# Two top-1 expert layers around rotary multi-head attention, with residuals

A Trainium2 kernel in raw Bass, and a series of changes to it. Each change is traced through the code, then its result is given.

The kernel applies a layer norm, a router and a top-1 expert layer, then attention over 16 sequences of 256 tokens, then a second expert layer. Each engine runs its own program, and numbered semaphores order them. Attention takes 64 groups of four heads in a software pipeline. In step `n` Pool splits queries and keys of group `n + 3` into high and low parts in `HiLo`, the tensor engine transposes and multiplies them, the vector engine takes row maxima, the scalar engine evaluates the exponentials, and the output of an earlier group is normalised and projected. PSUM bank 7 is shared in turn by the transposed maxima, the transposed values, the transposed `Yn` and the projection, and counts such as `yn_ready`, `ynT_ready` and `x_attn` hand it over.

## The inputs

The reference program's inputs, by name, type and shape:

~~~text
L0_attn_x: float32 [16, 256, 128]
L0_attn_wq: float32 [128, 128]
L0_attn_wk: float32 [128, 128]
L0_attn_wv: float32 [128, 128]
L0_attn_wproj: float32 [128, 128]
L0_attn_g_rms: float32 [8]
L0_ffn_Wr: float32 [8, 128]
L0_ffn_br: float32 [8]
L0_ffn_W1: float32 [8, 512, 128]
L0_ffn_b1: float32 [8, 512]
L0_ffn_W2: float32 [8, 128, 512]
L0_ffn_b2: float32 [8, 128]
~~~

## The kernel

This version passes the check below.

~~~python
import concourse.bass as bass
from concourse import mybir
from contextlib import ExitStack
import numpy as np
P = 128
SEQ_TILES = 2
N_SEQ = 16
N_TILES = N_SEQ * SEQ_TILES
T = SEQ_TILES * P
N_HEAD = 16
HD = P // N_HEAD
N_EXP = 8
D_FF = 512
FC = D_FF // P
EPS = 1e-5
S_TILES = N_TILES + N_EXP - 1
CH = 4
N_CHUNK = N_TILES // CH
GH = 4
N_GRP = N_HEAD // GH
SPLIT = 3 * HD
def program(nc, x, wqkvT, wpT, g_rms, wrT, br, w1T, b1, w2T, b2,
            ident, before, ones, expert_rank, tile_start, rope_cos, rope_sin, out):
    F32, F32R, I32 = mybir.dt.float32, mybir.dt.float32r, mybir.dt.int32
    ALU, ACT, AX = mybir.AluOpType, mybir.ActivationFunctionType, mybir.AxisListType.X
    ds = bass.ds
    sorted_x = nc.dram_tensor("sorted_x", [S_TILES * P, P], F32).ap()
    sorted_y = nc.dram_tensor("sorted_y", [S_TILES * P, P], F32).ap()
    x_tiles = x.rearrange("(j p) d -> p j d", p=P)
    out_tiles = out.rearrange("(j p) d -> p j d", p=P)
    sorted_x_tiles = sorted_x.rearrange("(t p) d -> p t d", p=P)
    sorted_y_tiles = sorted_y.rearrange("(t p) d -> p t d", p=P)
    ctx = ExitStack()
    with ctx:
        def sb(name, shape, dt=F32):
            return ctx.enter_context(nc.sbuf_tensor(name, shape, dt))
        def pb(name, shape=(P, 512), dt=F32):
            return ctx.enter_context(nc.psum_tensor(name, list(shape), dt))
        def sem(name):
            return ctx.enter_context(nc.semaphore(name))
        X = sb("X", [P, N_TILES, P])
        XN = sb("XN", [P, N_TILES, P])
        W1 = sb("W1", [P, N_EXP * D_FF])
        W2 = sb("W2", [P, N_EXP * D_FF])
        B1 = sb("B1", [P, N_EXP * D_FF])
        B2 = sb("B2", [P, N_EXP * P])
        Wqkv = sb("Wqkv", [P, 3 * P])
        Wp = sb("Wp", [P, P])
        Wr = sb("Wr", [P, N_EXP])
        Br = sb("Br", [P, N_EXP])
        I = sb("I", [P, P])
        Before = sb("Before", [P, P])
        Ones = sb("Ones", [P, P])
        Rank = sb("Rank", [P, N_EXP])
        Start = sb("Start", [1, S_TILES])
        G8 = sb("G8", [P, HD])
        Cos = sb("Cos", [P, SEQ_TILES, HD])
        Sin = sb("Sin", [P, SEQ_TILES, HD])
        RopeA = sb("RopeA", [P, SEQ_TILES, 2, HD])
        RopeB = sb("RopeB", [P, SEQ_TILES, 2, HD])
        St = sb("St", [P, N_TILES, 6])
        Mean = sb("Mean", [P, N_TILES])
        Dm = sb("Dm", [P, N_TILES])
        Var = sb("Var", [P, N_TILES])
        Std = sb("Std", [P, N_TILES])
        Rstd = sb("Rstd", [P, N_TILES])
        XnT = sb("XnT", [P, 2, CH * P])
        Lg = sb("Lg", [P, N_TILES, N_EXP])
        Hot = sb("Hot", [P, N_TILES, N_EXP])
        Seen = sb("Seen", [P, N_TILES, N_EXP])
        Mx = sb("Mx", [P, N_TILES])
        OneCol = sb("OneCol", [P, N_TILES])
        Base = sb("Base", [P, N_EXP])
        Pad = sb("Pad", [P, N_EXP])
        PadI = sb("PadI", [P, N_EXP], I32)
        End = sb("End", [P, N_EXP])
        SlotF = sb("SlotF", [P, N_TILES])
        SlotI = sb("SlotI", [P, N_TILES], I32)
        ExpC = sb("ExpC", [1, S_TILES, N_EXP])
        ExpF = sb("ExpF", [1, S_TILES])
        ExpI = sb("ExpI", [1, S_TILES], I32)
        Xs = sb("Xs", [P, 3, P])
        XsT = sb("XsT", [P, 3, P])
        Hs = sb("Hs", [P, 3, D_FF])
        HsT = sb("HsT", [P, 3, D_FF])
        Ys = sb("Ys", [P, 3, P])
        Qk = sb("Qk", [P, N_TILES, 2, P])
        V = sb("V", [P, N_TILES, P])
        Vg = sb("Vg", [P, N_GRP, SEQ_TILES, GH, 32])
        Sq = sb("Sq", [P, 2, SEQ_TILES, 2 * P])
        Ss = sb("Ss", [P, 2, SEQ_TILES * 2 * N_HEAD])
        Rr = sb("Rr", [P, 2, SEQ_TILES * 2 * N_HEAD])
        Nrm = sb("Nrm", [P, 2, SEQ_TILES, 2, P])
        Rot = sb("Rot", [P, 2, SEQ_TILES, 2, P])
        HiLo = sb("HiLo", [P, 2, SEQ_TILES, 2, GH, 4, HD], F32R)
        Zero = sb("Zero", [P, HD])
        Group = sb("Group", [P, 2, SEQ_TILES, 2, GH, HD])
        QkT = sb("QkT", [P, N_GRP, 2, T], F32R)
        Smax = sb("Smax", [P, N_GRP, GH, SEQ_TILES])
        Nmax = sb("Nmax", [P, N_GRP, SEQ_TILES, GH])
        NmaxT = sb("NmaxT", [GH, N_GRP, T], F32R)
        Pt = XN[:].rearrange("p (a h c x) d -> p a h c (x d)", a=2, h=GH, c=2)
        YuT = sb("YuT", [P, 2, T])
        Rden = sb("Rden", [P, SEQ_TILES, GH])
        Yn = sb("Yn", [P, SEQ_TILES, P])
        YnT = sb("YnT", [P, T])
        PS = pb("PS", [P, 8, 512])
        x_in = sem("x_in")
        route_in = sem("route_in")
        w_in = sem("w_in")
        pad_in = sem("pad_in")
        step_done = sem("step_done")
        stats_done = sem("stats_done")
        ss_sum = sem("ss_sum")
        rms_ready = sem("rms_ready")
        rotA_ready = sem("rotA_ready")
        tables_ready = sem("tables_ready")
        vg_ready = sem("vg_ready")
        ln_var = sem("ln_var")
        ln_std = sem("ln_std")
        xn_ready = sem("xn_ready")
        xnT_ps = sem("xnT_ps")
        xnT_ready = sem("xnT_ready")
        logits_ps = sem("logits_ps")
        totals_ready = sem("totals_ready")
        counts_ps = sem("counts_ps")
        slots_ready = sem("slots_ready")
        scattered = sem("scattered")
        xs_in = [sem(f"xs_in{u}") for u in range(3)]
        xsT_ps = sem("xsT_ps")
        xsT_ready = sem("xsT_ready")
        h_ps = sem("h_ps")
        h_ready = sem("h_ready")
        hT_ps = sem("hT_ps")
        hT_ready = sem("hT_ready")
        y_ps = sem("y_ps")
        y_ready = sem("y_ready")
        y_out = [sem(f"y_out{u}") for u in range(3)]
        gathered = [sem(f"gathered{c}") for c in range(N_CHUNK)]
        x_done = sem("x_done")
        stored = sem("stored")
        qkv_ps = sem("qkv_ps")
        sq_ready = sem("sq_ready")
        v_ready = sem("v_ready")
        ss_ready = sem("ss_ready")
        rms_std = sem("rms_std")
        nrm_ready = sem("nrm_ready")
        rotB_ready = sem("rotB_ready")
        qk_ready = sem("qk_ready")
        group_ready = sem("group_ready")
        hi_ready = sem("hi_ready")
        hilo_ready = sem("hilo_ready")
        qkT_ps = sem("qkT_ps")
        qkT_ready = sem("qkT_ready")
        max_in = [sem(f"max_in{g}") for g in range(N_GRP)]
        smax_ps = sem("smax_ps")
        smax_ready = sem("smax_ready")
        nmax_ready = sem("nmax_ready")
        nmaxT_ps = sem("nmaxT_ps")
        nmaxT_ready = sem("nmaxT_ready")
        score_ps = sem("score_ps")
        exp_ready = sem("exp_ready")
        yu_ps = sem("yu_ps")
        yu_ready = sem("yu_ready")
        yb_ps = sem("yb_ps")
        rden_ready = sem("rden_ready")
        yn_ready = sem("yn_ready")
        ynT_ps = sem("ynT_ps")
        ynT_ready = sem("ynT_ready")
        proj_ps = sem("proj_ps")
        x_attn = sem("x_attn")
        const_done = sem("const_done")
        block = ctx.enter_context(nc.Block())
        N_ALL = N_SEQ * N_GRP
        def after(n, first):
            return not (isinstance(n, int) and n < first)
        def attention(eng, step):
            def static(n):
                return lambda d: [(n + d, (n + d) % N_GRP, (n + d) // N_GRP)] if 0 <= n + d < N_ALL else []
            for n in range(-3, N_ALL + 4):
                step(static(n))
        N_STEP = S_TILES // 3
        @block.sync
        def _(sp):
            for c in range(4):
                a, b = c * N_TILES // 4, (c + 1) * N_TILES // 4
                sp.dma_start(X[:, a:b, :], x_tiles[:, a:b, :]).then_inc(x_in, 16)
            for dst, src in ((I, ident), (Wr, wrT), (Br, br.partition_broadcast(P)),
                             (Before, before), (Ones, ones), (Rank, expert_rank),
                             (Start, tile_start)):
                sp.dma_start(dst[:], src).then_inc(route_in, 16)
            for dst, src in ((W1, w1T), (W2, w2T), (B1, b1.partition_broadcast(P)),
                             (B2, b2.partition_broadcast(P)), (Wqkv, wqkvT), (Wp, wpT),
                             (G8, g_rms.partition_broadcast(P)), (Cos, rope_cos), (Sin, rope_sin)):
                sp.dma_start(dst[:], src).then_inc(w_in, 16)
            def experts(k):
                if k == 0:
                    sp.wait_ge(pad_in, 32)
                sp.wait_ge(scattered, 16 * N_TILES * (k + 1))
                def load(t, u, wait=True):
                    if wait:
                        sp.wait_ge(xsT_ps, k * S_TILES + t - 2)
                    sp.dma_start(Xs[:, u, :], sorted_x_tiles[:, ds(t, 1), :].squeeze(1)).then_inc(xs_in[u], 16)
                def store(t, u):
                    sp.wait_ge(y_ready, k * S_TILES + t + 1)
                    sp.dma_start(sorted_y_tiles[:, ds(t, 1), :].squeeze(1), Ys[:, u, :]).then_inc(y_out[u], 16)
                for u in range(3):
                    load(u, u, wait=False)
                with sp.Fori(1, N_STEP) as i:
                    for u in range(3):
                        load(3 * i + u, u)
                        store(3 * i + (u - 3), u)
                for u in range(3):
                    store(S_TILES - 3 + u, u)
            experts(0)
            def step(at):
                for m, g, b in at(2):
                    sp.wait_ge(nmaxT_ready, m + 1)
                    sp.dma_start(QkT[SPLIT:P:32, g, 0, :].bitcast(F32), NmaxT[:, g, :].bitcast(F32)).then_inc(max_in[g], 16)
            attention(sp, step)
            experts(1)
            for c in range(N_CHUNK):
                sp.wait_ge(x_done, N_CHUNK + c + 1)
                sp.dma_start(out_tiles[:, CH * c:CH * c + CH, :], X[:, CH * c:CH * c + CH, :]).then_inc(stored, 16)
            sp.wait_ge(stored, 16 * N_CHUNK)
        @block.gpsimd
        def _(pool):
            pool.dma_start(sorted_x[0:N_TILES * P, :], x).then_inc(pad_in, 16)
            pool.dma_start(sorted_x[N_TILES * P:S_TILES * P, :], x[0:(S_TILES - N_TILES) * P, :]).then_inc(pad_in, 16)
            nc.gpsimd.memset(HiLo[:, :, :, :, :, 3, :].bitcast(F32), 0.0).then_inc(const_done, 1)
            nc.gpsimd.memset(Vg[:], 0.0).then_inc(const_done, 1)
            pool.wait_ge(const_done, 2)
            nc.gpsimd.memset(Vg[:, :, :, :, HD:HD + 1], 1.0).then_inc(const_done, 1)
            nc.gpsimd.memset(HiLo[:, :, :, 1, :, 3, 0:1].bitcast(F32), 1.0).then_inc(const_done, 1)
            nc.gpsimd.memset(Zero[:], 0.0).then_inc(const_done, 1)
            pool.wait_ge(const_done, 5)
            def scatter(k):
                pool.wait_ge(slots_ready, k + 1)
                if k == 0:
                    pool.wait_ge(pad_in, 32)
                pool.wait_ge(xn_ready, [N_CHUNK, 3 * N_CHUNK][k])
                for j in range(N_TILES):
                    pool.indirect_dma_start(
                        sorted_x, bass.IndirectOffsetOnAxis(ap=SlotI[:, j:j + 1], axis=0),
                        XN[:, j, :], None).then_inc(scattered, 16)
            def gather(k):
                for u in range(3):
                    pool.wait_ge(y_out[u], 16 * N_STEP * (k + 1))
                for j in range(N_TILES):
                    pool.indirect_dma_start(
                        XN[:, j, :], None, sorted_y,
                        bass.IndirectOffsetOnAxis(ap=SlotI[:, j:j + 1], axis=0)).then_inc(gathered[j // CH], 16)
            scatter(0)
            pool.wait_ge(scattered, 16 * N_TILES)
            gather(0)
            pool.wait_ge(tables_ready, 1)
            with pool.Fori(0, N_SEQ // 2) as i:
                for par in range(2):
                    b = 2 * i + par
                    pool.wait_ge(nrm_ready, b + 1)
                    rot = Rot[:, par].rearrange("p t q (h s d) -> p (t q) h s d", s=2, d=HD // 2)
                    nrm = Nrm[:, par].rearrange("p t q (h s d) -> p (t q) h s d", s=2, d=HD // 2)
                    tab = RopeB[:].rearrange("p t q (s d) -> p (t q) s d", s=2)
                    for s in range(2):
                        last = nc.gpsimd.tensor_tensor(
                            rot[:, :, :, s, :], nrm[:, :, :, 1 - s, :],
                            tab[:, :, s, :].unsqueeze(2).to_broadcast([P, 2 * SEQ_TILES, N_HEAD, HD // 2]), ALU.mult)
                    last.then_inc(rotB_ready, 1)
            pool.wait_ge(qk_ready, N_SEQ)
            pool.wait_ge(v_ready, N_SEQ)
            def split(m, g, b):
                hl, src = HiLo[:, g % 2], Group[:, g % 2]
                wide = [P, SEQ_TILES, GH, HD]
                nc.gpsimd.tensor_copy(src, Qk[:, ds(SEQ_TILES * b, SEQ_TILES), :, GH * HD * g:GH * HD * (g + 1)]
                                      .rearrange("p t q (h d) -> p t q h d", d=HD)).then_inc(group_ready, 1)
                pool.wait_ge(group_ready, m + 1)
                if after(m, 2):
                    pool.wait_ge(qkT_ps, 2 * m - 2)
                for qk, hi in ((0, 0), (0, 2), (1, 0), (1, 1)):
                    last = nc.gpsimd.tensor_tensor(hl[:, :, qk, :, hi, :], src[:, :, qk],
                                                   Zero[:].unsqueeze(1).unsqueeze(1).to_broadcast(wide), ALU.add)
                last.then_inc(hi_ready, 1)
                if after(m, 1):
                    pool.wait_ge(hilo_ready, m)
                if after(m, 7):
                    pool.wait_ge(yu_ps, m - 6)
                pool.wait_ge(hi_ready, m + 1)
                for qk, lo in ((0, 1), (1, 2)):
                    last = nc.gpsimd.tensor_tensor(hl[:, :, qk, :, lo, :], src[:, :, qk],
                                                   hl[:, :, qk, :, 0, :].bitcast(F32), ALU.subtract)
                last.then_inc(hilo_ready, 1)
            def v_group(n, g, b):
                if isinstance(n, int) and n >= 4:
                    pool.wait_ge(yu_ps, n - 3)
                nc.gpsimd.tensor_copy(Vg[:, g, :, :, 0:HD],
                                      V[:, ds(SEQ_TILES * b, SEQ_TILES), GH * HD * g:GH * HD * (g + 1)]
                                      .rearrange("p t (h d) -> p t h d", d=HD)).then_inc(vg_ready, 1)
            def step(at):
                for m in at(3):
                    split(*m)
                for n in at(0):
                    v_group(*n)
            attention(pool, step)
            scatter(1)
            pool.wait_ge(scattered, 32 * N_TILES)
            gather(1)
        @block.tensor
        def _(pe):
            pe.wait_ge(route_in, 16 * 7)
            def transpose_chunk(c, base):
                n = base + c
                pe.wait_ge(xn_ready, n + 1)
                if n >= 2:
                    pe.wait_ge(xnT_ready, n - 1)
                for u in range(CH):
                    last = nc.tensor.transpose(PS[:, c % 2, u * P:(u + 1) * P], XN[:, CH * c + u, :], I[:])
                last.then_inc(xnT_ps, 1)
            def route(k):
                base = 2 * N_CHUNK * k
                for c in range(N_CHUNK + 1):
                    if c < N_CHUNK:
                        transpose_chunk(c, base)
                    if c >= 1:
                        pe.wait_ge(xnT_ready, base + c)
                        for u in range(CH):
                            j = CH * (c - 1) + u
                            last = nc.tensor.matmul(PS[:, 2, j * N_EXP:(j + 1) * N_EXP],
                                                    XnT[:, (c - 1) % 2, u * P:(u + 1) * P], Wr[:],
                                                    start=True, stop=True)
                        last.then_inc(logits_ps, 1)
                pe.wait_ge(totals_ready, k + 1)
                tot = Seen[:, N_TILES - 1, :]
                nc.tensor.matmul(PS[:, 3, 0:N_EXP], Before[:], tot, start=True, stop=True)
                nc.tensor.matmul(PS[:, 3, N_EXP:2 * N_EXP], Ones[:], tot, start=True, stop=True).then_inc(counts_ps, 1)
            def experts(k):
                K0 = k * S_TILES
                def x_transpose(t, u, third):
                    pe.wait_ge(xs_in[u], 16 * (k * N_STEP + 1) + 16 * third)
                    if later(t, 1):
                        pe.wait_ge(xsT_ready, K0 + t)
                    nc.tensor.transpose(PS[:, 0, 0:P], Xs[:, u, :], I[:]).then_inc(xsT_ps, 1)
                def up(t, u):
                    e = pe.value_load(ExpI[0:1, ds(t, 1)], min_val=0, max_val=N_EXP - 1)
                    pe.wait_ge(xsT_ready, K0 + t + 1)
                    if later(t, 3):
                        pe.wait_ge(h_ready, K0 + t - 2)
                    nc.tensor.matmul(PS[:, 1 + u, :], XsT[:, u, :], W1[:, ds(e * D_FF, D_FF)],
                                     start=True, stop=True).then_inc(h_ps, 1)
                def h_transpose(t, u):
                    pe.wait_ge(h_ready, K0 + t + 1)
                    if later(t, 3):
                        pe.wait_ge(hT_ready, K0 + t - 2)
                    for c in range(FC):
                        last = nc.tensor.transpose(PS[:, 4 + u, c * P:(c + 1) * P],
                                                   Hs[:, u, c * P:(c + 1) * P], I[:])
                    last.then_inc(hT_ps, 1)
                def down(t, u):
                    e = pe.value_load(ExpI[0:1, ds(t, 1)], min_val=0, max_val=N_EXP - 1)
                    pe.wait_ge(hT_ready, K0 + t + 1)
                    if later(t, 1):
                        pe.wait_ge(y_ready, K0 + t)
                    for c in range(FC):
                        last = nc.tensor.matmul(PS[:, 7, 0:P], HsT[:, u, c * P:(c + 1) * P],
                                                W2[:, ds(e * D_FF + c * P, P)], start=(c == 0), stop=(c == FC - 1))
                    last.then_inc(y_ps, 1)
                def later(t, lag):
                    return not (isinstance(t, int) and K0 + t < lag)
                if k == 0:
                    pe.wait_ge(w_in, 16 * 9)
                pe.wait_ge(slots_ready, k + 1)
                def step(s, u, third, static):
                    if not static or 0 <= s - 1 < S_TILES:
                        up(s - 1, (u - 1) % 3)
                    if not static or 0 <= s - 3 < S_TILES:
                        down(s - 3, u)
                    if not static or 0 <= s - 2 < S_TILES:
                        h_transpose(s - 2, (u - 2) % 3)
                    if not static or s < S_TILES:
                        x_transpose(s, u, third)
                for s in range(6):
                    step(s, s % 3, s // 3, True)
                with pe.Fori(2, N_STEP) as i:
                    for u in range(3):
                        step(3 * i + u, u, i, False)
                for s in range(S_TILES, S_TILES + 3):
                    step(s, s % 3, 0, True)
            route(0)
            experts(0)
            for c in range(N_CHUNK + 1):
                if c < N_CHUNK:
                    transpose_chunk(c, N_CHUNK)
                if c >= 1:
                    pe.wait_ge(xnT_ready, N_CHUNK + c)
                    for half in range(2):
                        b = 2 * (c - 1) + half
                        if b >= 2:
                            pe.wait_ge(nrm_ready, b - 1)
                            pe.wait_ge(v_ready, b - 1)
                        for tt in range(SEQ_TILES):
                            u = SEQ_TILES * half + tt
                            last = nc.tensor.matmul(PS[:, 2 + u, 0:3 * P],
                                                    XnT[:, (c - 1) % 2, u * P:(u + 1) * P], Wqkv[:],
                                                    start=True, stop=True)
                        last.then_inc(qkv_ps, 1)
            def qk_transpose(m, g, b):
                pe.wait_ge(hilo_ready, m + 1)
                for qk in range(2):
                    if after(m, 1):
                        pe.wait_ge(smax_ready, 4 * m - 1 + qk)
                    elif qk == 0:
                        pe.wait_ge(xnT_ready, 2 * N_CHUNK)
                    for tt in range(SEQ_TILES):
                        v = HiLo[:, g % 2, tt, qk].bitcast(F32).rearrange("p h s d -> p (h s d)")
                        last = nc.tensor.transpose(PS[:, qk, tt * P:(tt + 1) * P], v, I[:])
                    last.then_inc(qkT_ps, 1)
            def max_scores(m, g, b, h):
                if h == 0:
                    pe.wait_ge(qkT_ready, 2 * m + 2)
                if h >= 2:
                    pe.wait_ge(smax_ready, 4 * m + h - 1)
                rows = slice(32 * h, 32 * h + SPLIT)
                for tt in range(SEQ_TILES):
                    last = nc.tensor.matmul(PS[:, h % 2, tt * T:(tt + 1) * T], QkT[rows, g, 0, tt * P:(tt + 1) * P],
                                            QkT[rows, g, 1, :], start=True, stop=True)
                last.then_inc(smax_ps, 1)
            def max_transpose(m, g, b):
                pe.wait_ge(nmax_ready, m + 1)
                if g in (2, 3):
                    if after(m, 5):
                        pe.wait_ge(yn_ready, m - 4)
                elif g == 0:
                    if after(b, 2):
                        pe.wait_ge(ynT_ready, b - 1)
                elif after(b, 2):
                    pe.wait_ge(x_attn, b - 1)
                for tt in range(SEQ_TILES):
                    last = nc.tensor.transpose(PS[0:GH, 7, tt * P:(tt + 1) * P], Nmax[:, g, tt, :], I[:])
                last.then_inc(nmaxT_ps, 1)
            def scores(n, g, b, pair):
                if pair == 0:
                    pe.wait_ge(max_in[g], 16 * b + 16)
                if after(n, 1):
                    pe.wait_ge(exp_ready, 2 * n + pair - 1)
                for c in range(SEQ_TILES):
                    for h in (2 * pair, 2 * pair + 1):
                        rows = slice(32 * h, 32 * h + SPLIT + 1)
                        last = nc.tensor.matmul(PS[:, 2 + h, c * T:(c + 1) * T], QkT[rows, g, 1, c * P:(c + 1) * P],
                                                QkT[rows, g, 0, :], start=True, stop=True)
                last.then_inc(score_ps, 1)
            def values(n, g, b):
                pe.wait_ge(exp_ready, 2 * n + 2)
                pe.wait_ge(vg_ready, n + 1)
                if after(n, 1):
                    pe.wait_ge(yu_ready, n)
                for c in range(SEQ_TILES):
                    for h in range(GH):
                        last = nc.tensor.matmul(PS[32 * h:32 * h + 32, 6, 0:T], Vg[:, g, c, h, :],
                                                Pt[:, g % 2, h, c, :], start=(c == 0), stop=(c == SEQ_TILES - 1))
                last.then_inc(yu_ps, 1)
            def y_transpose(n, g, b):
                pe.wait_ge(yu_ready, n + 1)
                if not isinstance(n, int) or n + 4 < N_ALL:
                    pe.wait_ge(nmaxT_ready, n + 5)
                elif g == 0:
                    pe.wait_ge(ynT_ready, b)
                elif g == 1:
                    pe.wait_ge(x_attn, b)
                else:
                    pe.wait_ge(yn_ready, n)
                for tt in range(SEQ_TILES):
                    last = nc.tensor.transpose(PS[:, 7, tt * P:(tt + 1) * P], YuT[:, g % 2, tt * P:(tt + 1) * P], I[:])
                last.then_inc(yb_ps, 1)
            def yn_transpose(b):
                pe.wait_ge(yn_ready, 4 * b + 4)
                for tt in range(SEQ_TILES):
                    last = nc.tensor.transpose(PS[:, 7, tt * P:(tt + 1) * P], Yn[:, tt, :], I[:])
                last.then_inc(ynT_ps, 1)
            def project(n, b):
                pe.wait_ge(ynT_ready, b + 1)
                if not isinstance(n, int) or n - 3 < N_SEQ * N_GRP:
                    pe.wait_ge(yn_ready, n - 2)
                for tt in range(SEQ_TILES):
                    last = nc.tensor.matmul(PS[:, 7, tt * P:(tt + 1) * P], YnT[:, tt * P:(tt + 1) * P], Wp[:],
                                            start=True, stop=True)
                last.then_inc(proj_ps, 1)
            def step(at):
                for m in at(3):
                    qk_transpose(*m)
                for n in at(0):
                    scores(*n, 0)
                    scores(*n, 1)
                for m in at(3):
                    max_scores(*m, 0)
                    max_scores(*m, 1)
                for n in at(-1):
                    values(*n)
                for m in at(3):
                    max_scores(*m, 2)
                    max_scores(*m, 3)
                for n, g, b in at(-3):
                    if g == 3:
                        yn_transpose(b)
                for n, g, b in at(-4):
                    if g == 3:
                        project(n + 4, b)
                for m in at(2):
                    max_transpose(*m)
                for n in at(-2):
                    y_transpose(*n)
            attention(pe, step)
            route(1)
            experts(1)
        @block.scalar
        def _(act):
            def copy(dst, src):
                return nc.scalar.activation(dst, src, ACT.Copy)
            def normalise_and_transpose(f):
                act.wait_ge(ln_var, f + 1)
                nc.scalar.activation(Std[:], Var[:], ACT.Sqrt).then_inc(ln_std, 1)
                for c in range(N_CHUNK):
                    n = f * N_CHUNK + c
                    act.wait_ge(xnT_ps, n + 1)
                    if c >= 2:
                        if f == 1:
                            act.wait_ge(qkv_ps, 2 * (c - 1))
                        else:
                            act.wait_ge(logits_ps, (f // 2) * N_CHUNK + c - 1)
                    copy(XnT[:, c % 2, :], PS[:, c % 2, :]).then_inc(xnT_ready, 1)
                    if f == 1:
                        for b in (2 * c - 2, 2 * c - 1):
                            if b >= 0:
                                squares(b)
                            if b >= 1:
                                deviation(b - 1)
                if f == 1:
                    for b in (N_SEQ - 2, N_SEQ - 1):
                        squares(b)
                        deviation(b - 1)
                    deviation(N_SEQ - 1)
            def squares(b):
                act.wait_ge(qkv_ps, b + 1)
                if b >= 2:
                    act.wait_ge(ss_sum, b - 1)
                src = PS[:, 2 + 2 * (b % 2):4 + 2 * (b % 2), :]
                nc.scalar.activation(Sq[:, b % 2], src[:, :, 0:2 * P], ACT.Square).then_inc(sq_ready, 1)
                copy(V[:, SEQ_TILES * b:SEQ_TILES * b + SEQ_TILES, :], src[:, :, 2 * P:3 * P]).then_inc(v_ready, 1)
            def deviation(b):
                act.wait_ge(ss_ready, b + 1)
                nc.scalar.activation(Rr[:, b % 2], Ss[:, b % 2], ACT.Sqrt).then_inc(rms_std, 1)
            def experts(k):
                K0 = k * S_TILES
                def later(t, lag):
                    return not (isinstance(t, int) and K0 + t < lag)
                def x_evacuate(t, u):
                    act.wait_ge(xsT_ps, K0 + t + 1)
                    if later(t, 3):
                        act.wait_ge(h_ps, K0 + t - 2)
                    copy(XsT[:, u, :], PS[:, 0, 0:P]).then_inc(xsT_ready, 1)
                def relu(t, u):
                    act.wait_ge(hT_ps, K0 + t + 1)
                    if later(t, 3):
                        act.wait_ge(y_ps, K0 + t - 2)
                    nc.scalar.activation(HsT[:, u, :], PS[:, 4 + u, :], ACT.Relu).then_inc(hT_ready, 1)
                def step(s, u, static):
                    if not static or 0 <= s - 2 < S_TILES:
                        relu(s - 2, (u - 2) % 3)
                    if not static or s < S_TILES:
                        x_evacuate(s, u)
                for s in range(6):
                    step(s, s % 3, True)
                with act.Fori(2, N_STEP) as i:
                    for u in range(3):
                        step(3 * i + u, u, False)
                for s in range(S_TILES, S_TILES + 2):
                    step(s, s % 3, True)
            normalise_and_transpose(0)
            experts(0)
            normalise_and_transpose(1)
            def step(at):
                for m, g, b in at(3):
                    for qk in range(2):
                        act.wait_ge(qkT_ps, 2 * m + 1 + qk)
                        if qk == 0 and after(m, 4):
                            act.wait_ge(score_ps, 2 * (m - 3))
                        copy(QkT[:, g, qk, :], PS[:, qk, 0:T]).then_inc(qkT_ready, 1)
                for n, g, b in at(0):
                    for pair in range(2):
                        act.wait_ge(score_ps, 2 * n + pair + 1)
                        if pair == 0 and after(n, 2):
                            act.wait_ge(yu_ps, n - 1)
                        nc.scalar.activation(Pt[:, g % 2, 2 * pair:2 * pair + 2, :, :].rearrange("p h c t -> p (h c t)"),
                                             PS[:, 2 + 2 * pair:4 + 2 * pair, :].rearrange("p h t -> p (h t)"),
                                             ACT.Exp).then_inc(exp_ready, 1)
                for n, g, b in at(-1):
                    act.wait_ge(yu_ps, n + 1)
                    if after(n, 2):
                        act.wait_ge(yb_ps, n - 1)
                    copy(YuT[:, g % 2, :], PS[:, 6, 0:T]).then_inc(yu_ready, 1)
                for n, g, b in at(-3):
                    if g == 3:
                        act.wait_ge(ynT_ps, b + 1)
                        if after(b, 1):
                            act.wait_ge(proj_ps, b)
                        copy(YnT[:], PS[:, 7, 0:T]).then_inc(ynT_ready, 1)
                for m, g, b in at(2):
                    act.wait_ge(nmaxT_ps, m + 1)
                    nc.scalar.activation(NmaxT[:, g, :], PS[0:GH, 7, 0:T], ACT.Copy, bias=1.0).then_inc(nmaxT_ready, 1)
            attention(act, step)
            normalise_and_transpose(2)
            experts(1)
        @block.vector
        def _(dve):
            def link(ins):
                links[0] += 1
                ins.then_inc(step_done, 1)
                dve.wait_ge(step_done, links[0])
            links = [0]
            tt_, ts_ = nc.vector.tensor_tensor, nc.vector.tensor_scalar
            def layernorm(f):
                with dve.Fori(0, N_CHUNK) as c:
                    for u in range(CH):
                        last = nc.vector.bn_stats(St[:, ds(CH * c + u, 1), :].squeeze(1), X[:, ds(CH * c + u, 1), :].squeeze(1))
                    last.then_inc(stats_done, 1)
                dve.wait_ge(stats_done, N_CHUNK * (f + 1))
                tt_(Mean[:], St[:, :, 1], St[:, :, 4], ALU.add)
                tt_(Dm[:], St[:, :, 1], St[:, :, 4], ALU.subtract)
                link(tt_(Var[:], St[:, :, 2], St[:, :, 5], ALU.add))
                ts_(Mean[:], Mean[:], 0.5, None, ALU.mult)
                link(tt_(Dm[:], Dm[:], Dm[:], ALU.mult))
                link(nc.vector.scalar_tensor_tensor(out=Var[:], in0=Dm[:], scalar=P / 4.0, in1=Var[:],
                                                    op0=ALU.mult, op1=ALU.add))
                ts_(Var[:], Var[:], 1.0 / P, EPS, ALU.mult, ALU.add).then_inc(ln_var, 1)
                dve.wait_ge(ln_std, f + 1)
                link(nc.vector.reciprocal(Rstd[:], Std[:]))
                with dve.Fori(0, N_CHUNK) as c:
                    for u in range(CH):
                        j = ds(CH * c + u, 1)
                        last = ts_(XN[:, j, :].squeeze(1), X[:, j, :].squeeze(1), Mean[:, j], Rstd[:, j],
                                   ALU.subtract, ALU.mult)
                    last.then_inc(xn_ready, 1)
            def route(k):
                shape = [P, N_TILES, N_EXP]
                over_tiles = lambda a: a.unsqueeze(1).to_broadcast(shape)
                over_experts = lambda a: a.unsqueeze(2).to_broadcast(shape)
                dve.wait_ge(logits_ps, N_CHUNK * (k + 1))
                logits = PS[:, 2, 0:N_TILES * N_EXP].rearrange("p (j e) -> p j e", e=N_EXP)
                link(tt_(Lg[:], logits, over_tiles(Br[:]), ALU.add))
                link(nc.vector.tensor_reduce(Mx[:], Lg[:], AX, ALU.max))
                link(tt_(Hot[:], Lg[:], over_experts(Mx[:]), ALU.is_ge))
                link(tt_(Lg[:], Hot[:], over_tiles(Rank[:]), ALU.mult))
                link(nc.vector.tensor_reduce(Mx[:], Lg[:], AX, ALU.max))
                link(tt_(Hot[:], over_tiles(Rank[:]), over_experts(Mx[:]), ALU.is_equal))
                for e in range(N_EXP):
                    last = nc.vector.tensor_tensor_scan(Seen[:, :, e], OneCol[:], Hot[:, :, e], 0.0, ALU.mult, ALU.add)
                last.then_inc(totals_ready, 1)
                dve.wait_ge(counts_ps, k + 1)
                link(ts_(PadI[:], PS[:, 3, N_EXP:2 * N_EXP], float(P - 1), None, ALU.add))
                shift = P.bit_length() - 1
                link(ts_(PadI[:], PadI[:], shift, shift, ALU.logical_shift_right, ALU.logical_shift_left))
                link(nc.vector.tensor_copy(Pad[:], PadI[:]))
                link(nc.vector.tensor_tensor_scan(End[:], OneCol[:, 0:N_EXP], Pad[:], 0.0, ALU.mult, ALU.add))
                link(tt_(Base[:], End[:], Pad[:], ALU.subtract))
                link(tt_(Base[:], Base[:], PS[:, 3, 0:N_EXP], ALU.add))
                link(tt_(Seen[:], Seen[:], over_tiles(Base[:]), ALU.add))
                link(tt_(Seen[:], Seen[:], Hot[:], ALU.mult))
                link(nc.vector.tensor_reduce(SlotF[:], Seen[:], AX, ALU.add))
                ts_(SlotI[:], SlotF[:], -1.0, None, ALU.add)
                shape_t = [1, S_TILES, N_EXP]
                link(tt_(ExpC[:], End[0:1, :].unsqueeze(1).to_broadcast(shape_t),
                         Start[:].unsqueeze(2).to_broadcast(shape_t), ALU.is_le))
                link(nc.vector.tensor_reduce(ExpF[:], ExpC[:], AX, ALU.add))
                ts_(ExpI[:], ExpF[:], float(N_EXP - 1), None, ALU.min).then_inc(slots_ready, 1)
            def experts(k):
                K0 = k * S_TILES
                def later(t, lag):
                    return not (isinstance(t, int) and K0 + t < lag)
                def hidden(t, u):
                    e = dve.value_load(ExpI[0:1, ds(t, 1)], min_val=0, max_val=N_EXP - 1)
                    dve.wait_ge(h_ps, K0 + t + 1)
                    if later(t, 3):
                        dve.wait_ge(hT_ps, K0 + t - 2)
                    tt_(Hs[:, u, :], PS[:, 1 + u, :], B1[:, ds(e * D_FF, D_FF)], ALU.add).then_inc(h_ready, 1)
                def output(t, u, third):
                    e = dve.value_load(ExpI[0:1, ds(t, 1)], min_val=0, max_val=N_EXP - 1)
                    dve.wait_ge(y_ps, K0 + t + 1)
                    if later(t, 3):
                        dve.wait_ge(y_out[u], 16 * (k * N_STEP) + 16 * third)
                    tt_(Ys[:, u, :], PS[:, 7, 0:P], B2[:, ds(e * P, P)], ALU.add).then_inc(y_ready, 1)
                def step(s, u, third, static):
                    if not static or 0 <= s - 1 < S_TILES:
                        hidden(s - 1, (u - 1) % 3)
                    if not static or 0 <= s - 3 < S_TILES:
                        output(s - 3, u, third)
                if k == 0:
                    dve.wait_ge(w_in, 16 * 9)
                dve.wait_ge(slots_ready, k + 1)
                for s in range(3):
                    step(s, s, 0, True)
                for u in range(3):
                    step(3 + u, u, 0, True)
                with dve.Fori(2, N_STEP) as i:
                    for u in range(3):
                        step(3 * i + u, u, i - 1, False)
                for s in range(S_TILES, S_TILES + 3):
                    step(s, s % 3, N_STEP - 1, True)
            def residual(k):
                for c in range(N_CHUNK):
                    dve.wait_ge(gathered[c], 16 * CH * (k + 1))
                    xs = X[:, CH * c:CH * (c + 1), :]
                    nc.vector.scalar_tensor_tensor(out=xs, in0=XN[:, CH * c:CH * (c + 1), :], scalar=0.5, in1=xs,
                                                   op0=ALU.mult, op1=ALU.add).then_inc(x_done, 1)
            link(nc.vector.memset(OneCol[:], 1.0))
            dve.wait_ge(x_in, 16 * 4)
            layernorm(0)
            dve.wait_ge(route_in, 16 * 7)
            route(0)
            experts(0)
            half = HD // 2
            for qk in range(2):
                scale = HD ** -0.5 if qk == 0 else 1.0
                for a, c in ((0, half), (half, 0)):
                    wide = [P, SEQ_TILES, half]
                    g_same = G8[:, a:a + half].unsqueeze(1).to_broadcast(wide)
                    g_swap = G8[:, c:c + half].unsqueeze(1).to_broadcast(wide)
                    nc.vector.scalar_tensor_tensor(out=RopeA[:, :, qk, a:a + half], in0=Cos[:, :, a:a + half],
                                                   scalar=scale, in1=g_same, op0=ALU.mult, op1=ALU.mult)
                    last = nc.vector.scalar_tensor_tensor(out=RopeB[:, :, qk, a:a + half], in0=Sin[:, :, a:a + half],
                                                          scalar=scale, in1=g_swap, op0=ALU.mult, op1=ALU.mult)
            last.then_inc(tables_ready, 1)
            dve.wait_ge(tables_ready, 1)
            residual(0)
            dve.wait_ge(x_done, N_CHUNK)
            layernorm(1)
            def sums(b, par):
                dve.wait_ge(sq_ready, b + 1)
                if not (isinstance(b, int) and b < 2):
                    dve.wait_ge(rms_std, b - 1)
                nc.vector.tensor_reduce(Ss[:, par], Sq[:, par].rearrange("p t (n d) -> p (t n) d", d=HD),
                                        AX, ALU.add).then_inc(ss_sum, 1)
                dve.wait_ge(ss_sum, b + 1)
                ts_(Ss[:, par], Ss[:, par], 1.0 / HD, EPS, ALU.mult, ALU.add).then_inc(ss_ready, 1)
            def normalise(b, par):
                dve.wait_ge(rms_std, b + 1)
                nc.vector.reciprocal(Rr[:, par], Rr[:, par]).then_inc(rms_ready, 1)
                dve.wait_ge(rms_ready, b + 1)
                if not (isinstance(b, int) and b < 2):
                    dve.wait_ge(rotB_ready, b - 1)
                for tt in range(SEQ_TILES):
                    n = 2 * N_HEAD
                    last = tt_(Nrm[:, par, tt].rearrange("p q (h d) -> p (q h) d", d=HD),
                               PS[:, 2 + 2 * par + tt, 0:2 * P].rearrange("p (n d) -> p n d", d=HD),
                               Rr[:, par, n * tt:n * tt + n].unsqueeze(2).to_broadcast([P, n, HD]), ALU.mult)
                last.then_inc(nrm_ready, 1)
            def rotate(b, par):
                dst = Qk[:, ds(SEQ_TILES * b, SEQ_TILES)].rearrange("p t q (h d) -> p (t q) h d", d=HD)
                dve.wait_ge(nrm_ready, b + 1)
                tt_(dst, Nrm[:, par].rearrange("p t q (h d) -> p (t q) h d", d=HD),
                    RopeA[:].rearrange("p t q d -> p (t q) d").unsqueeze(2).to_broadcast([P, 2 * SEQ_TILES, N_HEAD, HD]),
                    ALU.mult).then_inc(rotA_ready, 1)
                dve.wait_ge(rotA_ready, b + 1)
                dve.wait_ge(rotB_ready, b + 1)
                tt_(Qk[:, ds(SEQ_TILES * b, SEQ_TILES)], Qk[:, ds(SEQ_TILES * b, SEQ_TILES)], Rot[:, par],
                    ALU.add).then_inc(qk_ready, 1)
            def qk_step(s, par, static):
                if not static or s < N_SEQ:
                    sums(s, par)
                if not static or 0 <= s - 1 < N_SEQ:
                    normalise(s - 1, 1 - par)
                if not static or 0 <= s - 2 < N_SEQ:
                    rotate(s - 2, par)
            for s in range(2):
                qk_step(s, s, True)
            with dve.Fori(1, N_SEQ // 2) as i:
                for par in range(2):
                    qk_step(2 * i + par, par, False)
            for s in range(N_SEQ, N_SEQ + 2):
                qk_step(s, s % 2, True)
            def step(at):
                for m, g, b in at(3):
                    for h in range(GH):
                        dve.wait_ge(smax_ps, 4 * m + h + 1)
                        nc.vector.tensor_reduce(Smax[:, g, h, :], PS[:, h % 2, :].rearrange("p (t s) -> p t s", s=T),
                                                AX, ALU.max).then_inc(smax_ready, 1)
                    dve.wait_ge(smax_ready, 4 * m + 4)
                    if after(m, 4):
                        dve.wait_ge(nmaxT_ps, m - 3)
                    ts_(Nmax[:, g].rearrange("p t h -> p h t"), Smax[:, g], 1.0, -1.0, ALU.add, ALU.mult)\
                        .then_inc(nmax_ready, 1)
                for n, g, b in at(-4):
                    if g == 3:
                        dve.wait_ge(proj_ps, b + 1)
                        xs = X[:, ds(SEQ_TILES * b, SEQ_TILES), :]
                        tt_(xs, PS[:, 7, 0:T].rearrange("p (t d) -> p t d", d=P), xs, ALU.add).then_inc(x_attn, 1)
                for n, g, b in at(-2):
                    dve.wait_ge(yb_ps, n + 1)
                    yb = PS[:, 7, 0:T].rearrange("p (t h r) -> p t h r", t=SEQ_TILES, r=32)
                    nc.vector.reciprocal(Rden[:], yb[:, :, :, HD]).then_inc(rden_ready, 1)
                    dve.wait_ge(rden_ready, n + 1)
                    if g == 0 and after(b, 1):
                        dve.wait_ge(ynT_ps, b)
                    tt_(Yn[:, :, GH * HD * g:GH * HD * (g + 1)].rearrange("p t (h d) -> p t h d", d=HD),
                        yb[:, :, :, 0:HD], Rden[:].unsqueeze(3).to_broadcast([P, SEQ_TILES, GH, HD]),
                        ALU.mult).then_inc(yn_ready, 1)
            attention(dve, step)
            dve.wait_ge(x_attn, N_SEQ)
            layernorm(2)
            route(1)
            experts(1)
            residual(1)
def kernel(**inputs):
    import concourse.bacc as bacc
    from concourse.bass_utils import run_bass_kernel_spmd
    def lay(a):
        return np.ascontiguousarray(a)
    a = {n.replace("L0_attn_", "").replace("L0_ffn_", ""): np.asarray(v) for n, v in inputs.items()}
    inv_freq = (1.0 / np.float32(10000.0) ** (np.arange(0, HD, 2, dtype=np.float32) / np.float32(HD))).astype(np.float32)
    freqs = np.outer(np.arange(T, dtype=np.float32), inv_freq).astype(np.float32)
    def bf16(v):
        import ml_dtypes
        return v.astype(ml_dtypes.bfloat16).astype(np.float32).reshape(SEQ_TILES, P, HD // 2).transpose(1, 0, 2)
    cos, sin = bf16(np.cos(freqs)), bf16(np.sin(freqs))
    row = np.arange(P)
    arrays = {
        "x": lay(a["x"].reshape(N_TILES * P, P)),
        "wqkvT": lay(np.concatenate([a["wq"].T, a["wk"].T, a["wv"].T], 1)),
        "wpT": lay(a["wproj"].T),
        "g_rms": lay(a["g_rms"]),
        "wrT": lay(a["Wr"].T),
        "br": lay(a["br"]),
        "w1T": lay(a["W1"].transpose(2, 0, 1).reshape(P, N_EXP * D_FF)),
        "b1": lay(a["b1"].reshape(N_EXP * D_FF)),
        "w2T": lay(a["W2"].reshape(N_EXP, P, FC, P).transpose(3, 0, 2, 1).reshape(P, N_EXP * D_FF)),
        "b2": lay(a["b2"].reshape(N_EXP * P)),
        "ident": np.eye(P, dtype=np.float32),
        "before": (row[:, None] < row[None, :]).astype(np.float32),
        "ones": np.ones((P, P), np.float32),
        "expert_rank": np.tile(N_EXP - np.arange(N_EXP, dtype=np.float32), (P, 1)),
        "tile_start": (P * np.arange(S_TILES, dtype=np.float32))[None, :],
        "rope_cos": lay(np.concatenate([cos, cos], -1)),
        "rope_sin": lay(np.concatenate([sin, -sin], -1)),
    }
    nc = bacc.Bacc("TRN2", target_bir_lowering=False, num_devices=1)
    args = [nc.dram_tensor(n, v.shape, mybir.dt.from_np(v.dtype), kind="ExternalInput").ap() for n, v in arrays.items()]
    out = nc.dram_tensor("out", (N_TILES * P, P), mybir.dt.float32, kind="ExternalOutput").ap()
    program(nc, *args, out)
    r = run_bass_kernel_spmd(nc, [arrays], core_ids=[0])
    return r.results[0]["out"].reshape(N_SEQ, T, P)
~~~

## The check

Each version is built for the chip and then run in the instruction-level simulator with its race detector on. The run must end, and the outputs must be finite and agree with the reference within bounds. A version can fail by a data race (a PSUM bank conflict among them), a semaphore race, a deadlock, NaN or inf, wrong values, a read of memory that it has not written, or a refusal by the build. The simulator fills memory that was never written with NaN and refuses most reads of bytes that still belong to an earlier tile.

## Change 1, to the kernel above

This one passes the check and is taken as given; some later changes start from it.

~~~diff
--- before.py
+++ after.py
@@ -19,6 +19,12 @@
 GH = 4
 N_GRP = N_HEAD // GH
 SPLIT = 3 * HD
+class Count:
+    def __init__(self, sem):
+        self.sem, self.n = sem, 0
+    def signal(self, ins):
+        ins.then_inc(self.sem, 1)
+        self.n = self.n + 1
 def program(nc, x, wqkvT, wpT, g_rms, wrT, br, w1T, b1, w2T, b2,
             ident, before, ones, expert_rank, tile_start, rope_cos, rope_sin, out):
     F32, F32R, I32 = mybir.dt.float32, mybir.dt.float32r, mybir.dt.int32
~~~

## Change 2, to the kernel above

~~~diff
--- before.py
+++ after.py
@@ -694,15 +694,8 @@
                 if k == 0:
                     dve.wait_ge(w_in, 16 * 9)
                 dve.wait_ge(slots_ready, k + 1)
-                for s in range(3):
-                    step(s, s, 0, True)
-                for u in range(3):
-                    step(3 + u, u, 0, True)
-                with dve.Fori(2, N_STEP) as i:
-                    for u in range(3):
-                        step(3 * i + u, u, i - 1, False)
-                for s in range(S_TILES, S_TILES + 3):
-                    step(s, s % 3, N_STEP - 1, True)
+                for s in range(S_TILES + 3):
+                    step(s, s % 3, max(s // 3 - 1, 0), True)
             def residual(k):
                 for c in range(N_CHUNK):
                     dve.wait_ge(gathered[c], 16 * CH * (k + 1))
@@ -776,8 +769,8 @@
             for s in range(N_SEQ, N_SEQ + 2):
                 qk_step(s, s % 2, True)
             def step(at):
-                for m, g, b in at(3):
-                    for h in range(GH):
+                def maxima(m, g, heads):
+                    for h in heads:
                         dve.wait_ge(smax_ps, 4 * m + h + 1)
                         nc.vector.tensor_reduce(Smax[:, g, h, :], PS[:, h % 2, :].rearrange("p (t s) -> p t s", s=T),
                                                 AX, ALU.max).then_inc(smax_ready, 1)
@@ -789,8 +782,10 @@
                 for n, g, b in at(-4):
                     if g == 3:
                         dve.wait_ge(proj_ps, b + 1)
-                        xs = X[:, ds(SEQ_TILES * b, SEQ_TILES), :]
+                        xs = X[:, SEQ_TILES * b:SEQ_TILES * (b + 1), :]
                         tt_(xs, PS[:, 7, 0:T].rearrange("p (t d) -> p t d", d=P), xs, ALU.add).then_inc(x_attn, 1)
+                for m, g, b in at(3):
+                    maxima(m, g, (0, 1))
                 for n, g, b in at(-2):
                     dve.wait_ge(yb_ps, n + 1)
                     yb = PS[:, 7, 0:T].rearrange("p (t h r) -> p t h r", t=SEQ_TILES, r=32)
@@ -801,6 +796,13 @@
                     tt_(Yn[:, :, GH * HD * g:GH * HD * (g + 1)].rearrange("p t (h d) -> p t h d", d=HD),
                         yb[:, :, :, 0:HD], Rden[:].unsqueeze(3).to_broadcast([P, SEQ_TILES, GH, HD]),
                         ALU.mult).then_inc(yn_ready, 1)
+                for m, g, b in at(3):
+                    maxima(m, g, (2, 3))
+                    dve.wait_ge(smax_ready, 4 * m + 4)
+                    if after(m, 4):
+                        dve.wait_ge(nmaxT_ps, m - 3)
+                    ts_(Nmax[:, g].rearrange("p t h -> p h t"), Smax[:, g], 1.0, -1.0, ALU.add, ALU.mult)\
+                        .then_inc(nmax_ready, 1)
             attention(dve, step)
             dve.wait_ge(x_attn, N_SEQ)
             layernorm(2)
~~~

On the vector engine the change unrolls the expert loop, moves the attention residual add ahead of the score maxima, and splits those into two `maxima` calls around the `Yn` work. Two things are to be checked: whether each `maxima` call waits only for `smax_ready` counts already signalled by then, and whether `project` can signal `proj_ps` before the vector engine reduces that step's heads.

After its `for h in heads` loop, `maxima` still runs `dve.wait_ge(smax_ready, 4 * m + 4)` and the `ts_` into `Nmax`. Only the vector engine's `tensor_reduce` signals `smax_ready`, once per head. At `n = -3` the call `maxima(m, g, (0, 1))` with `m = 0` signals 1 and 2, then waits for 4. Heads 2 and 3 belong to `maxima(m, g, (2, 3))`, which stands behind that wait on the same engine, so the count stays at 2.

The tensor engine finishes `max_scores` for heads 2 and 3, which need counts 1 and 2, and stops in `qk_transpose` for `m = 1`, which needs 3. `nmax_ready` stays 0, no `NmaxT` is made, and the sync engine waits for `nmaxT_ready` 1 without end.

In the tensor step `project` stands after `max_scores(*m, 2)`. At `n = 7` that head, of `m = 10`, needs `smax_ready` 41, while the vector engine would hold 40 and wait for `proj_ps` 1 before reducing. This second circle is never reached, because the vector engine stops ten steps earlier.

Verdict: it deadlocks.

Result: the version deadlocked.

~~~text
DeadlockException: Deadlock detected!
simulate(): machine quiescent with 61 timeline(s) still parked — deadlock:
  core 0 I-13152: parked on DeviceAcquire { device: Engine { engine: Activation, component: WAIT_STAGE }, role: OTHER, parts: DeviceParts { mask: 65535, mode: 0 } }
  core 0 I-139: parked on SemWait { wait: SyncWait { sync_type: semaphore, id: 166, ant_name: Some("nmaxT_ready"), wait_mode: sem_ge_imm, wait_value: Some(1), wait_reg: None }, receive_overhead_ns: 0 }
  core 0 I-2526: parked on DeviceAcquire { device: Engine { engine: PE, component: WAIT_STAGE }, role: OTHER, parts: DeviceParts { mask: 65535, mode: 0 } }
  core 0 I-2526: parked on SemWait { wait: SyncWait { sync_type: semaphore, id: 163, ant_name: Some("smax_ready"), wait_mode: sem_ge_imm, wait_value: Some(3), wait_reg: None }, receive_overhead_ns: 29 }
[cut]
~~~

## Change 3, on top of change 1

~~~diff
--- before.py
+++ after.py
@@ -115,7 +115,7 @@
         route_in = sem("route_in")
         w_in = sem("w_in")
         pad_in = sem("pad_in")
-        step_done = sem("step_done")
+        step_done = Count(sem("step_done"))
         stats_done = sem("stats_done")
         ss_sum = sem("ss_sum")
         rms_ready = sem("rms_ready")
@@ -183,7 +183,12 @@
         def attention(eng, step):
             def static(n):
                 return lambda d: [(n + d, (n + d) % N_GRP, (n + d) // N_GRP)] if 0 <= n + d < N_ALL else []
-            for n in range(-3, N_ALL + 4):
+            for n in range(-3, N_GRP):
+                step(static(n))
+            with eng.Fori(1, N_SEQ - 1) as b:
+                for g in range(N_GRP):
+                    step(lambda d: [(N_GRP * b + (g + d), (g + d) % N_GRP, b + (g + d) // N_GRP)])
+            for n in range(N_ALL - N_GRP, N_ALL + 4):
                 step(static(n))
         N_STEP = S_TILES // 3
         @block.sync
@@ -617,10 +622,9 @@
         @block.vector
         def _(dve):
             def link(ins):
-                links[0] += 1
-                ins.then_inc(step_done, 1)
-                dve.wait_ge(step_done, links[0])
-            links = [0]
+                chain.signal(ins)
+                dve.wait_ge(chain.sem, chain.n)
+            chain = step_done
             tt_, ts_ = nc.vector.tensor_tensor, nc.vector.tensor_scalar
             def layernorm(f):
                 with dve.Fori(0, N_CHUNK) as c:
@@ -807,6 +811,11 @@
                     tt_(Yn[:, :, GH * HD * g:GH * HD * (g + 1)].rearrange("p t (h d) -> p t h d", d=HD),
                         yb[:, :, :, 0:HD], Rden[:].unsqueeze(3).to_broadcast([P, SEQ_TILES, GH, HD]),
                         ALU.mult).then_inc(yn_ready, 1)
+                for n, g, b in at(-4):
+                    if g == 3:
+                        dve.wait_ge(proj_ps, b + 1)
+                        xs = X[:, ds(SEQ_TILES * b, SEQ_TILES), :]
+                        tt_(xs, PS[:, 7, 0:T].rearrange("p (t d) -> p t d", d=P), xs, ALU.add).then_inc(x_attn, 1)
             attention(dve, step)
             dve.wait_ge(x_attn, N_SEQ)
             layernorm(2)
~~~

The change wraps `step_done` in `Count`, runs the middle of `attention` as a `Fori` loop, and places a residual-add block at the end of the vector `step`. Two things are to be checked: whether every `Vg` overwrite in the loop still follows the `values` matmuls that read it, and whether each sequence's projection enters `X` once with one `x_attn` increment.

In the loop `n` is symbolic, so `v_group` skips its own wait. `split` runs just before it with `m = n + 3`, where `after(m, 7)` is true and `pool.wait_ge(yu_ps, m - 6)` asks for `n - 3`. `values` for `n - 4`, the last reader of that `Vg` slot, brings `yu_ps` to exactly `n - 3`, so the overwrite follows it.

The residual block ahead of the `Yn` work is still in `step`, so sequence 0 is added twice at `n = 7`. The second add passes `proj_ps` 1 again, reads bank 7 after `y_transpose` has overwritten it, so `X` is also wrong, and brings `x_attn` to 2.

At `n = 11` `project` fills bank 7 for sequence 1. `max_transpose` for `m = 13` has `g = 1`, `b = 3` and waits for `x_attn` 2, already there; its `nmax_ready` 14 came a step earlier. It writes `PS[0:GH, 7, ...]` while the first add for sequence 1, ordered only by `proj_ps` 2, reads that bank. The Trainium skill's page "PSUM — Partial Sum Buffer" says that the hardware does not arbitrate such accesses.

Verdict: it fails with a data race.

Result: the version failed with a data race.

~~~text
PsumBankConflict: PSUM bank conflict (core 0): DVE READ(PS) and the earlier PE WRITE(PS) both use PSUM bank 7, partitions 0-31, and nothing orders them: the earlier instruction is PE instruction #938 and engine DVE is only synchronized with PE instructions through #936. Two engines may not access one 2048-byte PSUM bank within the same 32-partition quadrant at the same time, reads included and whether or not their bytes overlap (here partitions 0-3 on PE and 0-127 on DVE): the bank is one single-ported RAM per partition and the hardware does not arbitrate. On trn2 the NEFF runs to completion and NRT reports TRAINIUM_NC_ERROR_TYPE_PSUM_COLLISION (NRT_EXEC_COMPLETED_WITH_ERR, code 1004), a colliding read can return corrupted data and a colliding Activation or DVE write is mostly dropped; measured for every pairing of a PE write, an Activation read or write and a DVE read or write in one block, clean across quadrants and across banks. Order the two with a semaphore wait, or put them on different banks. (neuron-cc's scheduler fences such pairs, in a pass concourse does not run; Tile serializes the accesses to each PSUM bank.)
[cut]
~~~

## Change 4, on top of change 1

~~~diff
--- before.py
+++ after.py
@@ -115,7 +115,7 @@
         route_in = sem("route_in")
         w_in = sem("w_in")
         pad_in = sem("pad_in")
-        step_done = sem("step_done")
+        step_done = Count(sem("step_done"))
         stats_done = sem("stats_done")
         ss_sum = sem("ss_sum")
         rms_ready = sem("rms_ready")
@@ -183,7 +183,12 @@
         def attention(eng, step):
             def static(n):
                 return lambda d: [(n + d, (n + d) % N_GRP, (n + d) // N_GRP)] if 0 <= n + d < N_ALL else []
-            for n in range(-3, N_ALL + 4):
+            for n in range(-3, N_GRP):
+                step(static(n))
+            with eng.Fori(1, N_SEQ - 1) as b:
+                for g in range(N_GRP):
+                    step(lambda d: [(N_GRP * b + (g + d), (g + d) % N_GRP, b + (g + d) // N_GRP)])
+            for n in range(N_ALL - N_GRP, N_ALL + 4):
                 step(static(n))
         N_STEP = S_TILES // 3
         @block.sync
@@ -282,21 +287,17 @@
                 pool.wait_ge(group_ready, m + 1)
                 if after(m, 2):
                     pool.wait_ge(qkT_ps, 2 * m - 2)
-                for qk, hi in ((0, 0), (0, 2), (1, 0), (1, 1)):
-                    last = nc.gpsimd.tensor_tensor(hl[:, :, qk, :, hi, :], src[:, :, qk],
-                                                   Zero[:].unsqueeze(1).unsqueeze(1).to_broadcast(wide), ALU.add)
+                for qk, his in ((0, slice(0, 3, 2)), (1, slice(0, 2))):
+                    last = nc.gpsimd.tensor_copy(hl[:, :, qk, :, his, :], src[:, :, qk].unsqueeze(3)
+                                                 .to_broadcast([P, SEQ_TILES, GH, 2, HD]))
                 last.then_inc(hi_ready, 1)
-                if after(m, 1):
-                    pool.wait_ge(hilo_ready, m)
-                if after(m, 7):
-                    pool.wait_ge(yu_ps, m - 6)
                 pool.wait_ge(hi_ready, m + 1)
                 for qk, lo in ((0, 1), (1, 2)):
                     last = nc.gpsimd.tensor_tensor(hl[:, :, qk, :, lo, :], src[:, :, qk],
                                                    hl[:, :, qk, :, 0, :].bitcast(F32), ALU.subtract)
                 last.then_inc(hilo_ready, 1)
             def v_group(n, g, b):
-                if isinstance(n, int) and n >= 4:
+                if after(n, 4):
                     pool.wait_ge(yu_ps, n - 3)
                 nc.gpsimd.tensor_copy(Vg[:, g, :, :, 0:HD],
                                       V[:, ds(SEQ_TILES * b, SEQ_TILES), GH * HD * g:GH * HD * (g + 1)]
@@ -617,10 +618,9 @@
         @block.vector
         def _(dve):
             def link(ins):
-                links[0] += 1
-                ins.then_inc(step_done, 1)
-                dve.wait_ge(step_done, links[0])
-            links = [0]
+                chain.signal(ins)
+                dve.wait_ge(chain.sem, chain.n)
+            chain = step_done
             tt_, ts_ = nc.vector.tensor_tensor, nc.vector.tensor_scalar
             def layernorm(f):
                 with dve.Fori(0, N_CHUNK) as c:
~~~

The change rolls `attention` into a `Fori` loop, wraps `step_done` in `Count`, replaces four adds in `split` by two broadcast copies, drops two waits there, and guards `v_group` with `after`. Two things are to be checked: whether the remaining waits order reuse of `Group`, `HiLo` and `Vg`, and whether `tensor_copy` into `HiLo` leaves the high parts that the subtraction needs.

Call `m` of `split` reuses the `Group` and `HiLo` slots of call `m - 2`. `qk_transpose` for `m - 2` reads that `HiLo` slot and brings `qkT_ps` to `2 * m - 2`, which `split` awaits before its copies into `HiLo`. `Group` is read only by Pool. Call `m - 1` waits for `hi_ready` count `m`, signalled by copies behind the subtractions of call `m - 2`. The Trainium skill's page "GPSIMD Engine Reference" says that each core finishes its share of one instruction before starting the next, so those reads are over. `values` for `n - 4` last read the `Vg` slot and brings `yu_ps` to `n - 3`; `after(n, 4)` is true for every loop value, so `v_group` awaits that count.

The adds wrote slots 0 and 2 for queries and 0 and 1 for keys; `slice(0, 3, 2)` and `slice(0, 2)` name the same slots. `src` and `src` plus `Zero` are one value meeting one `F32R` output conversion. After `hi_ready` `m + 1`, the subtraction reads slot 0 as stored, through `bitcast(F32)`, so the low part is what the conversion dropped.

Verdict: it passes the check.

Result: the version passed the check.

## Change 5, on top of change 4

~~~diff
--- before.py
+++ after.py
@@ -287,17 +287,21 @@
                 pool.wait_ge(group_ready, m + 1)
                 if after(m, 2):
                     pool.wait_ge(qkT_ps, 2 * m - 2)
-                for qk, his in ((0, slice(0, 3, 2)), (1, slice(0, 2))):
-                    last = nc.gpsimd.tensor_copy(hl[:, :, qk, :, his, :], src[:, :, qk].unsqueeze(3)
-                                                 .to_broadcast([P, SEQ_TILES, GH, 2, HD]))
+                for qk, hi in ((0, 0), (0, 2), (1, 0), (1, 1)):
+                    last = nc.gpsimd.tensor_tensor(hl[:, :, qk, :, hi, :], src[:, :, qk],
+                                                   Zero[:].unsqueeze(1).unsqueeze(1).to_broadcast(wide), ALU.add)
                 last.then_inc(hi_ready, 1)
+                if after(m, 1):
+                    pool.wait_ge(hilo_ready, m)
+                if after(m, 7):
+                    pool.wait_ge(yu_ps, m - 6)
                 pool.wait_ge(hi_ready, m + 1)
                 for qk, lo in ((0, 1), (1, 2)):
                     last = nc.gpsimd.tensor_tensor(hl[:, :, qk, :, lo, :], src[:, :, qk],
                                                    hl[:, :, qk, :, 0, :].bitcast(F32), ALU.subtract)
                 last.then_inc(hilo_ready, 1)
             def v_group(n, g, b):
-                if after(n, 4):
+                if isinstance(n, int) and n >= 4:
                     pool.wait_ge(yu_ps, n - 3)
                 nc.gpsimd.tensor_copy(Vg[:, g, :, :, 0:HD],
                                       V[:, ds(SEQ_TILES * b, SEQ_TILES), GH * HD * g:GH * HD * (g + 1)]
~~~

The change returns `split` to four adds of `Zero` with waits on `hilo_ready` and `yu_ps`, and limits the wait in `v_group` to integer `n`, while `attention` keeps its `Fori` loop. Two things are to be checked: whether the `yu_ps` wait in `split` protects `Vg` during loop iterations, and whether the `hilo_ready` and `yu_ps` counts awaited in `split` can always be reached.

The loop covers `n` from 4 to 59 with symbolic values, so the test in `v_group` is false there. Each Pool step first runs `split` with `m = n + 3`; `after(m, 7)` is true, and the awaited `yu_ps` count `m - 6` equals `n - 3`. `values` for `n - 4`, the previous reader of `Vg[:, g]`, raises `yu_ps` to exactly that count, and the copy into `Vg` stands behind the wait in Pool's program. Groups 0 to 3 fill each slot for the first time, and from `n = 60` the integer test makes `v_group` wait for `n - 3` itself.

`hilo_ready` count `m` comes from calls 0 to `m - 1`, all earlier in Pool's program: the seven unrolled steps before the loop supply 7 for `m = 7`. `yu_ps` `m - 6` comes from tensor step `m - 6`, which needs `hilo_ready` `m - 2` and `vg_ready` `m - 6`. Pool signalled those in its steps `m - 6` and `m - 7`, while it waits in step `m - 3`. Inside `attention` no other engine than the tensor engine awaits Pool, so no circle closes.

Verdict: it passes the check.

Result: the version passed the check.

## Change 6, on top of change 4

~~~diff
--- before.py
+++ after.py
@@ -287,17 +287,21 @@
                 pool.wait_ge(group_ready, m + 1)
                 if after(m, 2):
                     pool.wait_ge(qkT_ps, 2 * m - 2)
-                for qk, his in ((0, slice(0, 3, 2)), (1, slice(0, 2))):
-                    last = nc.gpsimd.tensor_copy(hl[:, :, qk, :, his, :], src[:, :, qk].unsqueeze(3)
-                                                 .to_broadcast([P, SEQ_TILES, GH, 2, HD]))
+                for qk, hi in ((0, 0), (0, 2), (1, 0), (1, 1)):
+                    last = nc.gpsimd.tensor_tensor(hl[:, :, qk, :, hi, :], src[:, :, qk],
+                                                   Zero[:].unsqueeze(1).unsqueeze(1).to_broadcast(wide), ALU.add)
                 last.then_inc(hi_ready, 1)
+                if after(m, 1):
+                    pool.wait_ge(hilo_ready, m)
+                if after(m, 7):
+                    pool.wait_ge(yu_ps, m - 6)
                 pool.wait_ge(hi_ready, m + 1)
                 for qk, lo in ((0, 1), (1, 2)):
                     last = nc.gpsimd.tensor_tensor(hl[:, :, qk, :, lo, :], src[:, :, qk],
                                                    hl[:, :, qk, :, 0, :].bitcast(F32), ALU.subtract)
                 last.then_inc(hilo_ready, 1)
             def v_group(n, g, b):
-                if after(n, 4):
+                if isinstance(n, int) and n >= 4:
                     pool.wait_ge(yu_ps, n - 3)
                 nc.gpsimd.tensor_copy(Vg[:, g, :, :, 0:HD],
                                       V[:, ds(SEQ_TILES * b, SEQ_TILES), GH * HD * g:GH * HD * (g + 1)]
@@ -537,8 +541,9 @@
                         for b in (2 * c - 2, 2 * c - 1):
                             if b >= 0:
                                 squares(b)
-                            if b >= 1:
-                                deviation(b - 1)
+                        for b in (2 * c - 4, 2 * c - 3):
+                            if b >= 0:
+                                deviation(b)
                 if f == 1:
                     for b in (N_SEQ - 2, N_SEQ - 1):
                         squares(b)
~~~

The change restores the adds and waits in `split` and the integer test in `v_group`, and makes the scalar engine's chunk loop call `deviation` after both `squares` calls, for earlier sequences. Two things are to be checked: whether each `qkv_ps` count awaited in `squares` depends only on `deviation` calls already issued, and whether `deviation` runs exactly once, in order, for all `N_SEQ` sequences.

In `normalise_and_transpose(1)`, trip `c` calls `squares` for `2 * c - 2` and `2 * c - 1`, and only then `deviation` for `2 * c - 4` and `2 * c - 3`. Trip 1 runs `squares(0)` and `squares(1)`; both `deviation` indices are negative. Trip 2 opens with `squares(2)`, which waits for `qkv_ps` 3.

The count stands at 2. The tensor engine's matmuls for `b = 2` first wait for `nrm_ready` 1. That is signalled by the vector engine's `normalise` for sequence 0, which waits for `rms_std` 1. `rms_std` is signalled only by `deviation`, and `deviation(0)` stands behind `squares(2)` and `squares(3)` on the scalar engine. The circle is closed; Pool waits on `nrm_ready` 1 beside it.

The last trip, `c = 7`, calls `deviation` for 10 and 11. After the loop the calls are 13, 14 and 15, so sequence 12 has none. `rms_std` could reach only 15, where `normalise` for sequence 15 needs 16. This second fault is not met, because the scalar engine already stands still in trip 2.

Verdict: it deadlocks.

Result: the version deadlocked.

~~~text
DeadlockException: Deadlock detected!
simulate(): machine quiescent with 10 timeline(s) still parked — deadlock:
  Core 0: ACT waits for PE, PE waits for DVE, DVE waits for ACT.
  The program has branches, so an instruction said to be still to come may never run.
  Core 0: ACT is stuck at I-3334 (EventSemaphore, just before kernel.py:557): qkv_ps (Sem145) is 2 and must be >= 3. PE I-1696 (Matmult, kernel.py:412) would add 1, but comes 2 instructions after I-1694, where PE is stuck; 13 more instructions would add to it.
  Core 0: PE is stuck at I-1694 (EventSemaphore, just before kernel.py:412): nrm_ready (Sem150) is 0 and must be >= 1. DVE I-4552 (TensorTensor, kernel.py:761) would add 1, but comes 2 instructions after I-4549, where DVE is stuck; 3 more instructions would add to it.
[cut]
~~~
